# A change to a kernel

A Trainium2 kernel in raw Bass. Each change is traced through the code before it is run; then its result is given, and at the end why.

## The kernel

This version passes the check below. Parts that the changes do not touch are left out, as marked.

~~~python
from contextlib import ExitStack
import numpy as np
import concourse.bass as bass
from concourse import mybir
F32 = mybir.dt.float32
I32 = mybir.dt.int32
U32 = mybir.dt.uint32
ALU = mybir.AluOpType
ACT = mybir.ActivationFunctionType
AX_X = mybir.AxisListType.X
P = 128
EPS = 1e-5
FLT_MAX = float(np.finfo(np.float32).max)
NAN_TO_NUM_INF = 1e4
def gnn_moe_program(nc, x, src, dst, ew, conv, gate_w, gate_b, w1, b1, w2, b2, out):
    N, D = x.shape
    (E,) = src.shape
    NE, _, F = w1.shape
    H = D // P
    TILES = -(-N // P)
    TAIL = N - (TILES - 1) * P
    NPAD = TILES * P
# ... lines 23 to 37 stand in the diff
    ST = ESLOT // P
    ROW = 2 * D + 2
    FAR = 1 << 20
    assert CAP <= ESLOT
    XG = [(0, 6), (6, 12), (12, 18), (18, TILES)]
    h_dram = [nc.dram_tensor(f"h{l}", (N, D), F32, kind="Internal").ap() for l in range(2)]
    ebuf = nc.dram_tensor("expert_rows", (NE * ESLOT, ROW), F32, kind="Internal").ap()
    with ExitStack() as ctx:
        def sb(name, shape, dt=F32):
            return ctx.enter_context(nc.sbuf_tensor(name, shape, dt))
        def sem(name):
# ... lines 49 to 55 stand in the diff
        edges = aggT[:, :, :].rearrange("p h n -> p (h n)")
        GE = GROUPS * P
# ... lines 58 to 82 stand in the diff
        we1 = sb("we1", [P, 2, H, F])
        we2 = sb("we2", [P, 2, FT, D])
        be2 = sb("be2", [1, 2, D])
        st = sb("st", [P, TILES, 6])
        mv = sb("mv", [P, TILES, 2])
        sd = sb("sd", [P, TILES])
        sq = sb("sq", [P, TILES])
        rs = sb("rs", [P, TILES])
        bst = sb("bst", [P, H, NB, 6])
# ... lines 92 to 100 left out
        rank_i = sb("rank_i", [P, NE], I32)
        rank = sb("rank", [P, NE])
        base_i = sb("base_i", [P, NE], I32)
        base = sb("base", [P, NE])
# ... lines 105 to 108 left out
        tok_i = sb("tok_i", [P, TILES], I32)
        tok_f = sb("tok_f", [P, TILES])
# ... lines 111 to 113 left out
        inT = [b[:, FT * ESLOT:(FT + H) * ESLOT].rearrange("p (h s) -> p h s", h=H) for b in (xf, zf)]
        erow = [af[:, i * ST * ROW:(i + 1) * ST * ROW].rearrange("p (s r) -> p s r", s=ST) for i in range(2)]
        yv = af[:, 2 * ST * ROW:2 * ST * ROW + D]
# ... lines 117 to 123 stand in the diff
        meta_in = sem("meta_in")
        small_in = sem("small_in")
        consts = sem("consts")
        pads = sem("pads")
        tail_zero = sem("tail_zero")
        fill_ready = sem("fill_ready")
        filled = sem("filled")
        dve_chain = sem("dve_chain")
        meta_f = sem("meta_f")
        meta_rel = sem("meta_rel")
        pe_meta = sem("pe_meta")
        metaE_done = sem("metaE_done")
        var_ready = sem("var_ready")
        sqrt_done = sem("sqrt_done")
        rows_norm = sem("rows_norm")
        pe_tr = sem("pe_tr")
        tr_out = sem("tr_out")
        pe_h = sem("pe_h")
        h_out = sem("h_out")
        h_stored = sem("h_stored")
        staged = sem("staged")
        pool_go = sem("pool_go")
# ... lines 146 to 151 stand in the diff
        bvar_ready = sem("bvar_ready")
        bsqrt_done = sem("bsqrt_done")
        coef_ready = sem("coef_ready")
        y_out = sem("y_out")
        act_in = sem("act_in")
# ... lines 157 to 170 left out
        in_out = sem("in_out")
# ... lines 172 to 179 left out
        B2, G, B, BNG, BNB = range(5)
        VEC = NE * FT
        def vec(l, which, h=None):
            c = VEC + (l * 5 + which) * H
            return cols[:, c:c + H] if h is None else cols[:, c + h:c + h + 1]
# ... lines 185 to 191 stand in the diff
            xt = x[0:(TILES - 1) * P, :].rearrange("(t p) d -> p t d", p=P)
            for g, (a, b) in enumerate(XG):
                if b == TILES:
                    sp.wait_ge(tail_zero, 1)
                    sp.dma_start(rows[0:TAIL, TILES - 1, D:2 * D], x[(TILES - 1) * P:, :]).then_inc(x_in[g], 16)
                    b -= 1
                sp.dma_start(rows[:, a:b, D:2 * D], xt[:, a:b, :]).then_inc(x_in[g], 16)
            whole, rest = CHUNKS - 1 - (GROUPS - 1) * P, E - (CHUNKS - 1) * P
            sp.wait_ge(meta_zero, 4)
            for ap, to in ((src, metaI[:, 0]), (dst, metaI[:, 1]), (ew, metaF[:, 2])):
                g3, cut = (GROUPS - 1) * P * P, (CHUNKS - 1) * P
# ... lines 203 to 221 stand in the diff
                sp.dma_start(be2[:, e % 2, :], b2[e:e + 1, :]).then_inc(w_in[e % 2], 16)
            for l in range(2):
                ht = h_dram[l][0:(TILES - 1) * P, :].rearrange("(t p) d -> p t d", p=P)
                for a, b in XG:
                    sp.wait_ge(h_out, l * NP + -(-b // 2))
                    if b == TILES:
                        b -= 1
# ... lines 229 to 234 stand in the diff
            for a, b in XG:
                sp.wait_ge(x1_ready, -(-b // 2))
                if b == TILES:
                    b -= 1
                    sp.dma_start(out[b * P:, :], rows[0:TAIL, b, D:2 * D]).then_inc(x1_stored, 16)
                sp.dma_start(ot[:, a:b, :], rows[:, a:b, D:2 * D]).then_inc(x1_stored, 16)
            sp.wait_ge(dispatched, 16 * TILES)
            for e in range(NE):
                if e >= 2:
                    sp.wait_ge(y_ready, ST * (e - 1))
# ... lines 245 to 252 left out
        def _(pool):
# ... lines 254 to 260 left out
            nc.gpsimd.iota(base_i[:, :], [[ESLOT, NE]], base=0, channel_multiplier=0).then_inc(consts, 1)
            nc.gpsimd.iota(tok_i[:, :], [[P, TILES]], base=0, channel_multiplier=1).then_inc(consts, 1)
            nc.gpsimd.memset(ident[:, :], 0.0).then_inc(consts, 1)
            nc.gpsimd.memset(upper[:, :], 1.0).then_inc(consts, 1)
            nc.gpsimd.memset(ones[:, :], 1.0).then_inc(consts, 1)
            pool.wait_ge(consts, 8)
            nc.gpsimd.affine_select(out=ident[:, :], in_=ident[:, :], compare_op=ALU.not_equal, fill=1.0, base=0,
                                    pattern=[[-1, P]], channel_multiplier=1).then_inc(consts, 1)
            nc.gpsimd.affine_select(out=upper[:, :], in_=upper[:, :], compare_op=ALU.is_ge, fill=0.0, base=0,
                                    pattern=[[1, P]], channel_multiplier=-1).then_inc(consts, 1)
# ... lines 271 to 279 stand in the diff
                    for b in range(2):
                        pool.wait_ge(staged, i * 2 + (l * (BLOCKS + 1) + b + 1))
                        pool.sem_inc(pool_go, 1)
                        for k in range(BLOCK):
                            nc.gpsimd.indirect_dma_start(
# ... lines 285 to 290 stand in the diff
                    out=ebuf, out_offset=bass.IndirectOffsetOnAxis(ap=slot_i[:, t:t + 1], axis=0),
                    in_=rows[:, t, :], in_offset=None, bounds_check=NE * ESLOT - 1, oob_is_err=False,
                ).then_inc(dispatched, 16)
            pool.wait_ge(x1_stored, 16 * 5)
            for i in range(NE * ST):
                e, s = divmod(i, ST)
                pool.wait_ge(y_ready, i + 1)
                nc.gpsimd.indirect_dma_start(
                    out=out, out_offset=bass.IndirectOffsetOnAxis(ap=erow[e % 2][:, s, 2 * D:2 * D + 1].bitcast(I32), axis=0),
                    in_=yo[:, i % 4, :], in_offset=None, bounds_check=N - 1, oob_is_err=False,
                ).then_inc(y_sent[i % 4], 16)
# ... lines 302 to 317 stand in the diff
                    a = relT[:, g, :] if k == 1 else metaF[:, k, g, :]
# ... lines 319 to 372 stand in the diff
                pe.wait_ge(act_in, (NB + need) * H)
                if j >= 2:
                    pe.wait_ge(x1_ready, j - 1)
                for k in range(w):
                    for h in range(H):
# ... lines 378 to 385 stand in the diff
                    for h in range(H):
                        nc.tensor.matmul(o, aggT[:, h, (t + k) * P:(t + k + 1) * P], gw[:, h, :], start=(h == 0), stop=False)
                    mm = nc.tensor.matmul(o, ones[0:1, :], gb[:, :], start=False, stop=True)
            mm.then_inc(pe_gate, 1)
            pe.wait_ge(hot_ready, 1)
# ... lines 391 to 404 stand in the diff
                    n = e * FT + f
                    if n >= 3:
                        pe.wait_ge(hid_out, n - 2)
                    for h in range(H):
# ... lines 409 to 414 stand in the diff
                    if n >= 3:
                        pe.wait_ge(y_read, n - 2)
                    o = bank[5 + n % 3][:, 0:D]
                    for f in range(FT):
                        nc.tensor.matmul(o, hid[e % 2][:, f, s * P:(s + 1) * P], we2[:, e % 2, f, :], start=(f == 0), stop=False)
# ... lines 420 to 464 stand in the diff
                    act.wait_ge(coef_ready, 2 * l + k + 1)
                    for n in range(NB * H):
                        j, fo = divmod(n, H)
                        a = zT[:, fo, 512 * j:512 * j + WIDTH[j]]
                        if k == 0:
                            nc.scalar.activation(a, a, ACT.Relu, bias=bof[:, fo:fo + 1], scale=bsc[:, fo:fo + 1]).then_inc(y_out, 1)
                        elif l == 0:
                            nc.scalar.activation(a, a, ACT.Relu, bias=bof[:, fo:fo + 1], scale=bsc[:, fo:fo + 1]).then_inc(act_in, 1)
# ... lines 473 to 480 stand in the diff
                act.wait_ge(pe_in, e + 1)
                if e >= 2:
                    act.wait_ge(pe_y, ST * (e - 1))
                for h in range(H):
                    c = nc.scalar.copy(inT[e % 2][:, h, :], bank[h][:, :])
                c.then_inc(in_out, 1)
                for f in range(FT):
                    n = e * FT + f
                    act.wait_ge(pe_hid, n + 1)
                    nc.scalar.activation(hid[e % 2][:, f, 0:CAP], bank[2 + n % 3][:, 0:CAP], ACT.Relu,
                                         bias=expert_bias(e, f)).then_inc(hid_out, 1)
        @block.vector
        def _(dve):
            chain = [0]
            def then(ins):
# ... lines 496 to 585 stand in the diff
                    then(c)
                    nc.vector.tensor_scalar(bsd[:, :], bmv[:, :, 1], EPS, None, ALU.add).then_inc(bvar_ready, 1)
# ... lines 588 to 591 left out
                    nc.vector.tensor_tensor(bof[:, :], vec(l, (B, BNB)[k]), bms[:, :], ALU.subtract).then_inc(coef_ready, 1)
            dve.wait_ge(coef_ready, 4)
            for n in range(NB * H):
                j, fo = divmod(n, H)
# ... lines 596 to 608 left out
            def each(a):
                return a[:, :].rearrange("p (o e) -> p o e", o=1).broadcast_to([P, TILES, NE])
# ... lines 611 to 659 left out
    conv = []
# ... lines 661 to 681 left out
~~~

## The check

Each version is built for the chip and then run in the instruction-level simulator with its race detector on. The run must end, and the outputs must be finite and agree with the reference within bounds. A version can fail by a data race, a semaphore race, a deadlock, NaN or inf, wrong values, a read of memory that it has not written, or a refusal by the build. The simulator fills memory that was never written with NaN and refuses most reads of bytes that still belong to an earlier tile.

## Change 1, to the kernel above

~~~diff
--- before.py
+++ after.py
@@ -23,15 +23,18 @@
     CHUNKS = -(-E // P)
     GROUPS = -(-CHUNKS // P)
     CROSS = TILES - 1
-    SLOTS = CHUNKS + CROSS
-    BLOCK = 10
-    GROUP = 5
+    BLOCK = 8
+    GROUP = 4
     BODY = 2 * BLOCK
-    ITER = SLOTS // BODY
-    BLOCKS = SLOTS // BLOCK
-    NGROUP = SLOTS // GROUP
-    assert SLOTS % BODY == 0 and H == 2
+    ITER = CHUNKS // BODY
+    BLOCKS = CHUNKS // BLOCK
+    NGROUP = CHUNKS // GROUP
+    XGROUP = CROSS // GROUP
+    assert CROSS <= 24 and 96 + CHUNKS <= 512
+    assert CHUNKS % BODY == 0 and CROSS % GROUP == 0 and H == 2
     NB = -(-N // 512)
+    EARLY = [-(-(CHUNKS * 512 * (j + 1) // N + 10) // BODY) for j in range(NB)]
+    EARLY = [i for i in EARLY if i <= ITER - 3]
     FT = F // P
     CAP = max(1, -(-5 * N // (4 * NE)))
     ESLOT = 512
@@ -49,7 +52,7 @@
             return ctx.enter_context(nc.semaphore(name))
         rows = sb("rows", [P, TILES, ROW])
         xnT = sb("xnT", [P, H, NPAD])
-        aggT = sb("aggT", [P, H, NPAD])
+        aggT = sb("aggT", [P, H, NPAD + P])
         zT = sb("zT", [P, H, NPAD])
         msgs = sb("msgs", [P, BODY, D])
         S = sb("S", [P, 2 * GROUP, P])
@@ -58,25 +61,31 @@
         metaI = edges[:, 0:2 * GE].bitcast(I32).rearrange("p (k g e) -> p k g e", k=2, e=P)
         metaF = edges[:, 2 * GE:5 * GE].rearrange("p (k g e) -> p k g e", k=3, e=P)
         relT = edges[:, 5 * GE:6 * GE].rearrange("p (g e) -> p g e", e=P)
-        metaE = sb("metaE", [P, 3, SLOTS + BLOCK])
+        metaE = sb("metaE", [P, 3, CHUNKS + BLOCK])
+        metaX = sb("metaX", [P, 3, CROSS])
+        idx_x = sb("idx_x", [P, CROSS], I32)
         idx_now = sb("idx_now", [P, 2, BLOCK], I32)
         relw_now = sb("relw_now", [P, 2, 2, BLOCK])
-        offs = sb("offs", [1, SLOTS], I32)
+        offs_f = sb("offs_f", [1, CHUNKS])
+        offs = sb("offs", [1, CHUNKS], I32)
+        late_f = sb("late_f", [1, NB + 1])
+        late_i = sb("late_i", [1, 1], I32)
         iota_i = sb("iota_i", [P, P], I32)
         iota_f = sb("iota_f", [P, P])
         bound_i = sb("bound_i", [P, CROSS], I32)
         bound = sb("bound", [P, CROSS])
-        le_first, gt_first, pick = (
+        gt_first, pick = (
             edges[:, 6 * GE + P + k * GROUPS * CROSS:6 * GE + P + (k + 1) * GROUPS * CROSS].rearrange("p (g u) -> p g u", g=GROUPS)
-            for k in range(3))
-        t0 = sb("t0", [P, GROUPS])
-        t0n = sb("t0n", [P, GROUPS])
+            for k in range(2))
+        nfar = sb("nfar", [P, GROUPS])
         ident = sb("ident", [P, P])
         upper = sb("upper", [P, P])
         ones = sb("ones", [P, P])
         wc = sb("wc", [P, 2, 2, H, D])
         b1row = sb("b1row", [1, 2, D])
         colsrc = edges[:, 6 * GE:6 * GE + P]
+        farW = edges[:, 7 * GE:8 * GE].rearrange("p (g e) -> p g e", e=P)
+        far = edges[:, 8 * GE:9 * GE].rearrange("p (g e) -> p g e", e=P)
         cols = sb("cols", [P, P])
         gw = sb("gw", [P, H, NE])
         gb = sb("gb", [1, NE])
@@ -117,7 +126,7 @@
         ymask = af[:, 2 * ST * ROW + D:2 * ST * ROW + 2 * D]
         ya = af[:, 2 * ST * ROW + 2 * D:2 * ST * ROW + 3 * D]
         yo = msgs[:, 0:4, :]
-        fill = msgs[:, 0:3, :].rearrange("p c d -> p (c d)")[:, 0:ROW]
+        fill = zT[:, 0, 0:ROW]
         bank = [ctx.enter_context(nc.psum_tensor(f"bank{i}", [P, 512], F32)) for i in range(8)]
         x_in = [sem(f"x_in{g}") for g in range(len(XG))]
         meta_zero = sem("meta_zero")
@@ -146,6 +155,14 @@
         got = [sem(f"got{j}") for j in range(BODY)]
         s_ready = sem("s_ready")
         p_ready = sem("p_ready")
+        late_ready = sem("late_ready")
+        pe_far = sem("pe_far")
+        x_got = sem("x_got")
+        x_s = sem("x_s")
+        x_p = sem("x_p")
+        x_acc = sem("x_acc")
+        x_z = sem("x_z")
+        x_zout = sem("x_zout")
         acc_done = sem("acc_done")
         pe_z = sem("pe_z")
         z_out = sem("z_out")
@@ -185,7 +202,7 @@
         PAIRS = [(2 * j, min(2, TILES - 2 * j)) for j in range(-(-TILES // 2))]
         NP = len(PAIRS)
         WIDTH = [min(512, N - 512 * j) for j in range(NB)]
-        ACC = GROUP + SLOTS
+        ACC = GROUP + CHUNKS
         block = ctx.enter_context(nc.Block())
         @block.sync
         def _(sp):
@@ -203,19 +220,6 @@
                 sp.dma_start(to[:, 0:GROUPS - 1, :], ap[0:g3].rearrange("(g c e) -> c g e", c=P, e=P)).then_inc(meta_in, 16)
                 sp.dma_start(to[0:whole, GROUPS - 1, :], ap[g3:cut].rearrange("(c e) -> c e", e=P)).then_inc(meta_in, 16)
                 sp.dma_start(to[whole:whole + 1, GROUPS - 1, 0:rest], ap[cut:E].rearrange("(c e) -> c e", c=1)).then_inc(meta_in, 16)
-            for l in range(2):
-                for k in range(2):
-                    sp.dma_start(wc[:, l, k], conv[l]["w1" if k == 0 else "w2"].rearrange("(h p) n -> p h n", p=P)).then_inc(small_in, 16)
-                sp.dma_start(b1row[:, l, :], conv[l]["b1"].rearrange("(a n) -> a n", a=1)).then_inc(small_in, 16)
-                for k, name in enumerate(("b2", "g", "b", "bng", "bnb")):
-                    r = VEC + (l * 5 + k) * H
-                    sp.dma_start(colsrc[r:r + H, :], conv[l][name].rearrange("(h p) -> h p", p=P)).then_inc(small_in, 16)
-            sp.dma_start(colsrc[0:NE * FT, :], b1.rearrange("e (f p) -> (e f) p", p=P)).then_inc(small_in, 16)
-            sp.dma_start(gw[:, :, :], gate_w.rearrange("(h p) n -> p h n", p=P)).then_inc(small_in, 16)
-            sp.dma_start(gb[:, :], gate_b.rearrange("(a n) -> a n", a=1)).then_inc(small_in, 16)
-            sp.wait_ge(fill_ready, 2)
-            for i in range(NE * ST):
-                sp.dma_start(ebuf[i * P:(i + 1) * P, :], fill).then_inc(filled, 16)
             def load_expert(e):
                 sp.dma_start(we1[:, e % 2], w1[e].rearrange("(h p) f -> p h f", p=P)).then_inc(w_in[e % 2], 16)
                 sp.dma_start(we2[:, e % 2], w2[e].rearrange("(f p) n -> p f n", p=P)).then_inc(w_in[e % 2], 16)
@@ -229,6 +233,9 @@
                         sp.dma_start(h_dram[l][b * P:, :], rows[0:TAIL, b, 0:D]).then_inc(h_stored, 16)
                     sp.dma_start(ht[:, a:b, :], rows[:, a:b, 0:D]).then_inc(h_stored, 16)
                 if l == 0:
+                    sp.wait_ge(fill_ready, 2)
+                    for i in range(NE * ST):
+                        sp.dma_start(ebuf[i * P:(i + 1) * P, :], fill).then_inc(filled, 16)
                     load_expert(0)
                     load_expert(1)
             ot = out[0:(TILES - 1) * P, :].rearrange("(t p) d -> p t d", p=P)
@@ -271,9 +278,9 @@
             nc.gpsimd.memset(fill, 0.0).then_inc(fill_ready, 1)
             pool.wait_ge(fill_ready, 1)
             nc.gpsimd.memset(fill[:, 2 * D:2 * D + 1].bitcast(I32), FAR).then_inc(fill_ready, 1)
-            nc.gpsimd.memset(metaE[:, :, SLOTS:], 0.0).then_inc(pads, 1)
+            nc.gpsimd.memset(metaE[:, :, CHUNKS:], 0.0).then_inc(pads, 1)
             nc.gpsimd.memset(zT[:, :, N:], 0.0).then_inc(pads, 1)
-            pool.wait_ge(filled, 16 * NE * ST)
+            late = None
             for l in range(2):
                 pool.wait_ge(h_stored, 16 * 5 * (l + 1))
                 with pool.Fori(0, ITER, 1) as i:
@@ -285,6 +292,21 @@
                                 out=msgs[:, b * BLOCK + k, :], out_offset=None, in_=h_dram[l],
                                 in_offset=bass.IndirectOffsetOnAxis(ap=idx_now[:, b, k:k + 1], axis=0),
                             ).then_inc(got[b * BLOCK + k], 16)
+                if late is None:
+                    pool.wait_ge(late_ready, 1)
+                    late = pool.value_load(late_i[0:1, 0:1], min_val=0, max_val=E + NB)
+                with pool.If(late > 0):
+                    pool.wait_ge(acc_done, (l + 1) * ACC)
+                    for u in range(CROSS):
+                        if u >= BODY and u % GROUP == 0:
+                            pool.wait_ge(x_acc, l * CROSS + u - BODY + GROUP)
+                        nc.gpsimd.indirect_dma_start(
+                            out=msgs[:, u % BODY, :], out_offset=None, in_=h_dram[l],
+                            in_offset=bass.IndirectOffsetOnAxis(ap=idx_x[:, u:u + 1], axis=0),
+                        ).then_inc(x_got, 16)
+                        if u % GROUP == GROUP - 1:
+                            pool.wait_ge(x_got, 16 * (l * CROSS + u + 1))
+            pool.wait_ge(filled, 16 * NE * ST)
             pool.wait_ge(slots_ready, 1)
             for t in range(TILES):
                 nc.gpsimd.indirect_dma_start(
@@ -302,16 +324,35 @@
         @block.tensor
         def _(pe):
             pe.wait_ge(consts, 10)
-            def rows_to_T(n, col0):
-                for j, (t, w) in enumerate(PAIRS):
-                    pe.wait_ge(rows_norm, n * TILES + t + w)
-                    if j >= 2:
-                        pe.wait_ge(tr_out, n * NP + j - 1)
+            def rows_to_T(n, j):
+                t, w = PAIRS[j]
+                pe.wait_ge(rows_norm, n * TILES + t + w)
+                if j >= 2:
+                    pe.wait_ge(tr_out, n * NP + j - 1)
+                for h in range(H):
+                    for k in range(w):
+                        mm = nc.tensor.transpose(bank[6 + j % 2][:, h * 256 + k * P:h * 256 + (k + 1) * P],
+                                                 rows[:, t + k, h * P:(h + 1) * P], ident[:, :])
+                mm.then_inc(pe_tr, 1)
+            def h_rows(l, j):
+                t, w = PAIRS[j]
+                if l == 0:
+                    pe.wait_ge(tr_out, j + 1)
+                else:
+                    pe.wait_ge(act_in, min(NB, -(-(t + w) * P // 512)) * H)
+                if j >= 2:
+                    pe.wait_ge(h_out, l * NP + j - 1)
+                for k in range(w):
+                    o = bank[4 + j % 2][:, k * D:(k + 1) * D]
                     for h in range(H):
-                        for k in range(w):
-                            mm = nc.tensor.transpose(bank[col0 + j % 2][:, h * 256 + k * P:h * 256 + (k + 1) * P],
-                                                     rows[:, t + k, h * P:(h + 1) * P], ident[:, :])
-                    mm.then_inc(pe_tr, 1)
+                        nc.tensor.matmul(o, (xnT, zT)[l][:, h, (t + k) * P:(t + k + 1) * P], wc[:, l, 0, h, :], start=(h == 0), stop=False)
+                    mm = nc.tensor.matmul(o, ones[0:1, :], b1row[:, l, :], start=False, stop=True)
+                mm.then_inc(pe_h, 1)
+            def z_block(j, fo, b):
+                for h in range(H):
+                    mm = nc.tensor.matmul(bank[b][:, 0:WIDTH[j]], wc[:, l, 1, h, fo * P:(fo + 1) * P],
+                                          aggT[:, h, 512 * j:512 * j + WIDTH[j]], start=(h == 0), stop=(h == H - 1))
+                return mm
             pe.wait_ge(meta_rel, 1)
             for k in range(3):
                 for g in range(GROUPS):
@@ -319,54 +360,74 @@
                     mm = nc.tensor.transpose(bank[k][:, g * P:(g + 1) * P], a, ident[:, :])
             for k in range(3):
                 for g in range(GROUPS):
-                    mm = nc.tensor.matmul(bank[3][:, k * 32:k * 32 + CROSS], metaF[:, k, g, :], pick[:, g, :],
+                    a = farW[:, g, :] if k == 2 else metaF[:, k, g, :]
+                    mm = nc.tensor.matmul(bank[3][:, k * 32:k * 32 + CROSS], a, pick[:, g, :],
                                           start=(g == 0), stop=(g == GROUPS - 1))
             for g in range(GROUPS):
-                mm = nc.tensor.matmul(bank[4][0:1, g * P:(g + 1) * P], t0n[:, g:g + 1], ident[:, :], start=True, stop=True)
+                nc.tensor.matmul(bank[3][0:1, 24:25], nfar[:, g:g + 1], ones[:, 0:1], start=(g == 0), stop=(g == GROUPS - 1))
+            for g in range(GROUPS):
+                nc.tensor.matmul(bank[3][0:1, 96 + g * P:min(96 + (g + 1) * P, 512)], metaF[:, 1, g, 0:1], ident[:, 0:min(P, CHUNKS - g * P)], start=True, stop=True)
             pe.wait_ge(small_in, 16 * 19)
-            mm = nc.tensor.transpose(bank[5][:, 0:P], colsrc, ident[:, :])
-            mm.then_inc(pe_meta, 1)
-            rows_to_T(0, 6)
+            nc.tensor.transpose(bank[5][:, 0:P], colsrc, ident[:, :]).then_inc(pe_meta, 1)
+            for j in range(NP + 2):
+                if j < NP:
+                    rows_to_T(0, j)
+                if j == 2:
+                    pe.wait_ge(metaE_done, 4)
+                if j >= 2:
+                    h_rows(0, j - 2)
+            late = None
             for l in range(2):
-                srcT = xnT if l == 0 else zT
-                for j, (t, w) in enumerate(PAIRS):
-                    if l == 0:
-                        pe.wait_ge(tr_out, j + 1)
-                    else:
-                        pe.wait_ge(act_in, min(NB, (t + w) * P // 512 + 1 if ((t + w) * P) % 512 else (t + w) * P // 512) * H)
-                    if j >= 2:
-                        pe.wait_ge(h_out, l * NP + j - 1)
-                    if j == 0:
-                        pe.wait_ge(metaE_done, 5)
-                    for k in range(w):
-                        o = bank[j % 2][:, k * D:(k + 1) * D]
-                        for h in range(H):
-                            nc.tensor.matmul(o, srcT[:, h, (t + k) * P:(t + k + 1) * P], wc[:, l, 0, h, :], start=(h == 0), stop=False)
-                        mm = nc.tensor.matmul(o, ones[0:1, :], b1row[:, l, :], start=False, stop=True)
-                    mm.then_inc(pe_h, 1)
-                pe.wait_ge(h_out, (l + 1) * NP)
-                with pe.Fori(0, ITER, 1) as i:
-                    for q in range(4):
-                        pe.wait_ge(s_ready, i * 4 + (l * (NGROUP + 1) + q + 1))
-                        pe.wait_ge(acc_done, i * (4 * GROUP) + (l * ACC + q * GROUP))
+                if l:
+                    for j in range(NP):
+                        h_rows(1, j)
+                for n, (a, b) in enumerate(zip([0] + EARLY, EARLY + [ITER])):
+                    with pe.Fori(a, b, 1) as i:
+                        for q in range(4):
+                            pe.wait_ge(s_ready, i * 4 + (l * (NGROUP + 1) + q + 1))
+                            pe.wait_ge(acc_done, i * (4 * GROUP) + (l * ACC + q * GROUP))
+                            for k in range(GROUP):
+                                j = q * GROUP + k
+                                pe.wait_ge(got[j], i * 16 + 16 * (l * ITER + 1))
+                                o = bank[2 * (q % 2) + k // 2]
+                                for h in range(H):
+                                    mm = nc.tensor.matmul(o[:, (k % 2) * 256 + h * P:(k % 2) * 256 + (h + 1) * P],
+                                                          msgs[:, j, h * P:(h + 1) * P], S[:, (q % 2) * GROUP + k, :],
+                                                          start=True, stop=True)
+                            mm.then_inc(p_ready, 1)
+                    if b < ITER:
+                        pe.wait_ge(acc_done, l * ACC + GROUP + b * BODY)
+                        for fo in range(H):
+                            if n >= 2:
+                                pe.wait_ge(z_out, l * NB * H + (n - 2) * H + fo + 1)
+                            z_block(n, fo, 4 + (n * H + fo) % 4).then_inc(pe_z, 1)
+                if late is None:
+                    pe.wait_ge(late_ready, 1)
+                    late = pe.value_load(late_i[0:1, 0:1], min_val=0, max_val=E + NB)
+                pe.wait_ge(acc_done, (l + 1) * ACC)
+                with pe.If(late > 0):
+                    for g in range(XGROUP):
+                        pe.wait_ge(x_s, l * XGROUP + g + 1)
+                        pe.wait_ge(x_got, 16 * (l * CROSS + (g + 1) * GROUP))
+                        if g:
+                            pe.wait_ge(x_acc, l * CROSS + g * GROUP)
                         for k in range(GROUP):
-                            j = q * GROUP + k
-                            pe.wait_ge(got[j], i * 16 + 16 * (l * ITER + 1))
-                            o = bank[3 * (q % 2) + k // 2]
+                            u = g * GROUP + k
                             for h in range(H):
-                                mm = nc.tensor.matmul(o[:, (k % 2) * 256 + h * P:(k % 2) * 256 + (h + 1) * P],
-                                                      msgs[:, j, h * P:(h + 1) * P], S[:, (q % 2) * GROUP + k, :],
-                                                      start=True, stop=True)
-                        mm.then_inc(p_ready, 1)
-                pe.wait_ge(acc_done, (l + 1) * ACC)
-                for n in range(NB * H):
-                    j, fo = divmod(n, H)
-                    if n >= 8:
-                        pe.wait_ge(z_out, l * NB * H + n - 7)
-                    for h in range(H):
-                        mm = nc.tensor.matmul(bank[n % 8][:, 0:WIDTH[j]], wc[:, l, 1, h, fo * P:(fo + 1) * P],
-                                              aggT[:, h, 512 * j:512 * j + WIDTH[j]], start=(h == 0), stop=(h == H - 1))
-                    mm.then_inc(pe_z, 1)
+                                mm = nc.tensor.matmul(bank[k // 2][:, (k % 2) * 256 + h * P:(k % 2) * 256 + (h + 1) * P],
+                                                      msgs[:, u % BODY, h * P:(h + 1) * P], S[:, k, :], start=True, stop=True)
+                        mm.then_inc(x_p, 1)
+                    pe.wait_ge(x_acc, (l + 1) * CROSS)
+                    pe.wait_ge(z_out, l * NB * H + len(EARLY) * H)
+                    for n in range(len(EARLY) * H):
+                        if n:
+                            pe.wait_ge(x_zout, l * len(EARLY) * H + n)
+                        z_block(n // H, n % H, 4).then_inc(x_z, 1)
+                    pe.wait_ge(x_zout, (l + 1) * len(EARLY) * H)
+                for n in range(len(EARLY) * H, NB * H):
+                    if n >= 4:
+                        pe.wait_ge(z_out, l * NB * H + n - 3)
+                    z_block(n // H, n % H, 4 + n % 4).then_inc(pe_z, 1)
                 pe.wait_ge(z_out, (l + 1) * NB * H)
             for j, (t, w) in enumerate(PAIRS):
                 need = min(NB, -(-(t + w) * P // 512))
@@ -378,8 +439,13 @@
                         mm = nc.tensor.transpose(bank[j % 2][:, k * D + h * P:k * D + (h + 1) * P],
                                                  zT[:, h, (t + k) * P:(t + k + 1) * P], ident[:, :])
                 mm.then_inc(pe_back, 1)
-            rows_to_T(1, 6)
-            for j, (t, w) in enumerate(PAIRS):
+            for j in range(NP + 2):
+                if j < NP:
+                    rows_to_T(1, j)
+                if j < 2:
+                    continue
+                j -= 2
+                t, w = PAIRS[j]
                 pe.wait_ge(tr_out, NP + j + 1)
                 for k in range(w):
                     o = bank[2][:, (t + k) * NE:(t + k + 1) * NE]
@@ -391,14 +457,14 @@
             hots = hot[:, :, :].rearrange("p t e -> p (t e)")
             nc.tensor.matmul(bank[3][:, 0:TILES * NE], upper[:, :], hots, start=True, stop=True)
             nc.tensor.matmul(bank[4][:, 0:TILES * NE], ones[:, :], hots, start=True, stop=True).then_inc(pe_rank, 1)
-            for e in range(NE):
+            def expert_in(e):
                 pe.wait_ge(erow_in[e % 2], 16 * (e // 2 + 1))
-                if e >= 1:
-                    pe.wait_ge(in_out, e)
                 for h in range(H):
                     for s in range(ST):
                         mm = nc.tensor.transpose(bank[h][:, s * P:(s + 1) * P], erow[e % 2][:, s, h * P:(h + 1) * P], ident[:, :])
                 mm.then_inc(pe_in, 1)
+            expert_in(0)
+            for e in range(NE):
                 pe.wait_ge(in_out, e + 1)
                 pe.wait_ge(w_in[e % 2], 48 * (e // 2 + 1))
                 for f in range(FT):
@@ -409,6 +475,8 @@
                         mm = nc.tensor.matmul(bank[2 + n % 3][:, 0:CAP], we1[:, e % 2, h, f * P:(f + 1) * P], inT[e % 2][:, h, 0:CAP],
                                               start=(h == 0), stop=(h == H - 1))
                     mm.then_inc(pe_hid, 1)
+                if e + 1 < NE:
+                    expert_in(e + 1)
                 pe.wait_ge(hid_out, (e + 1) * FT)
                 for s in range(ST):
                     n = e * ST + s
@@ -420,45 +488,91 @@
                     nc.tensor.matmul(o, ones[0:1, :], be2[:, e % 2, :], start=False, stop=True).then_inc(pe_y, 1)
         @block.scalar
         def _(act):
-            def layernorm_sqrt(n):
-                act.wait_ge(var_ready, n + 1)
-                nc.scalar.activation(sq[:, :], sd[:, :], ACT.Sqrt).then_inc(sqrt_done, 1)
-            def T_out(n, to, col0):
-                for j, (t, w) in enumerate(PAIRS):
-                    act.wait_ge(pe_tr, n * NP + j + 1)
-                    nc.scalar.copy(to[:, :, t * P:(t + w) * P],
-                                   bank[col0 + j % 2][:, :].rearrange("p (h n) -> p h n", h=H)[:, :, 0:w * P]).then_inc(tr_out, 1)
+            def layernorm_sqrt(n, g):
+                a, b = XG[g]
+                act.wait_ge(var_ready, n * len(XG) + g + 1)
+                nc.scalar.activation(sq[:, a:b], sd[:, a:b], ACT.Sqrt).then_inc(sqrt_done, 1)
+            def T_out(n, to, j):
+                t, w = PAIRS[j]
+                act.wait_ge(pe_tr, n * NP + j + 1)
+                nc.scalar.copy(to[:, :, t * P:(t + w) * P],
+                               bank[6 + j % 2][:, :].rearrange("p (h n) -> p h n", h=H)[:, :, 0:w * P]).then_inc(tr_out, 1)
+            def h_rows_out(l, j):
+                t, w = PAIRS[j]
+                act.wait_ge(pe_h, l * NP + j + 1)
+                nc.scalar.activation(rows[:, t:t + w, 0:D], bank[4 + j % 2][:, 0:w * D].rearrange("p (t d) -> p t d", t=w),
+                                     ACT.Relu).then_inc(h_out, 1)
+            def z_out_block(j, fo, b):
+                return nc.scalar.activation(zT[:, fo, 512 * j:512 * j + WIDTH[j]], bank[b][:, 0:WIDTH[j]], ACT.Identity,
+                                            bias=vec(l, B2, fo))
+            def norm_pairs(n, each):
+                layernorm_sqrt(n, 0)
+                for g in range(len(XG)):
+                    if g + 1 < len(XG):
+                        layernorm_sqrt(n, g + 1)
+                    for j in range(XG[g][0] // 2, -(-XG[g][1] // 2)):
+                        each(j)
             def stage(b, c0):
                 nc.scalar.copy(idx_now[:, b, :], metaE[:, 0, bass.ds(c0, BLOCK)])
                 nc.scalar.copy(relw_now[:, b, :, :], metaE[:, 1:3, bass.ds(c0, BLOCK)]).then_inc(staged, 1)
+            act.wait_ge(meta_zero, 4)
+            for l in range(2):
+                for k in range(2):
+                    act.dma_start(wc[:, l, k], conv[l]["w1" if k == 0 else "w2"].rearrange("(h p) n -> p h n", p=P)).then_inc(small_in, 16)
+                act.dma_start(b1row[:, l, :], conv[l]["b1"].rearrange("(a n) -> a n", a=1)).then_inc(small_in, 16)
+                for k, name in enumerate(("b2", "g", "b", "bng", "bnb")):
+                    r = VEC + (l * 5 + k) * H
+                    act.dma_start(colsrc[r:r + H, :], conv[l][name].rearrange("(h p) -> h p", p=P)).then_inc(small_in, 16)
+            act.dma_start(colsrc[0:NE * FT, :], b1.rearrange("e (f p) -> (e f) p", p=P)).then_inc(small_in, 16)
+            act.dma_start(gw[:, :, :], gate_w.rearrange("(h p) n -> p h n", p=P)).then_inc(small_in, 16)
+            act.dma_start(gb[:, :], gate_b.rearrange("(a n) -> a n", a=1)).then_inc(small_in, 16)
             act.wait_ge(meta_in, 16 * 9)
             nc.scalar.copy(metaF[:, 0:2], metaI[:, :]).then_inc(meta_f, 1)
-            layernorm_sqrt(0)
-            act.wait_ge(pe_meta, 1)
-            act.wait_ge(pads, 2)
-            for k in range(3):
-                nc.scalar.copy(metaE[:, k, 0:CHUNKS], bank[k][:, 0:CHUNKS]).then_inc(metaE_done, 1)
-            nc.scalar.copy(cols[:, :], bank[5][:, 0:P]).then_inc(metaE_done, 1)
-            T_out(0, xnT, 6)
+            def first_pair(j):
+                if j == 0:
+                    act.wait_ge(pe_meta, 1)
+                    act.wait_ge(pads, 1)
+                    for k in range(3):
+                        nc.scalar.copy(metaE[:, k, 0:CHUNKS], bank[k][:, 0:CHUNKS]).then_inc(metaE_done, 1)
+                    nc.scalar.copy(cols[:, :], bank[5][:, 0:P]).then_inc(metaE_done, 1)
+                T_out(0, xnT, j)
+                if j >= 2:
+                    h_rows_out(0, j - 2)
+            norm_pairs(0, first_pair)
+            h_rows_out(0, NP - 2)
+            h_rows_out(0, NP - 1)
+            late = None
             for l in range(2):
-                for j, (t, w) in enumerate(PAIRS):
-                    act.wait_ge(pe_h, l * NP + j + 1)
-                    nc.scalar.activation(rows[:, t:t + w, 0:D], bank[j % 2][:, 0:w * D].rearrange("p (t d) -> p t d", t=w),
-                                         ACT.Relu).then_inc(h_out, 1)
+                if l:
+                    for j in range(NP):
+                        h_rows_out(1, j)
                 act.wait_ge(metaE_done, 5)
                 stage(0, 0)
                 stage(1, BLOCK)
-                with act.Fori(0, ITER - 1, 1) as i:
-                    for b in range(2):
-                        act.wait_ge(acc_done, i * BODY + (l * ACC + GROUP + (b + 1) * BLOCK))
-                        stage(b, i * BODY + (b + 2) * BLOCK)
+                ends = [e + 1 for e in EARLY]
+                for n, (a, b) in enumerate(zip([0] + ends, ends + [ITER - 1])):
+                    with act.Fori(a, b, 1) as i:
+                        for k in range(2):
+                            act.wait_ge(acc_done, i * BODY + (l * ACC + GROUP + (k + 1) * BLOCK))
+                            stage(k, i * BODY + (k + 2) * BLOCK)
+                    if n < len(EARLY):
+                        if n == 0 and l == 0:
+                            act.wait_ge(filled, 16 * NE * ST)
+                        for fo in range(H):
+                            act.wait_ge(pe_z, l * NB * H + n * H + fo + 1)
+                            z_out_block(n, fo, 4 + (n * H + fo) % 4).then_inc(z_out, 1)
                 act.wait_ge(acc_done, l * ACC + GROUP + (BLOCKS - 1) * BLOCK)
-                stage(0, SLOTS)
-                for n in range(NB * H):
-                    j, fo = divmod(n, H)
+                stage(0, CHUNKS)
+                if late is None:
+                    act.wait_ge(late_ready, 1)
+                    late = act.value_load(late_i[0:1, 0:1], min_val=0, max_val=E + NB)
+                with act.If(late > 0):
+                    for n in range(len(EARLY) * H):
+                        act.wait_ge(x_z, l * len(EARLY) * H + n + 1)
+                        z_out_block(n // H, n % H, 4).then_inc(x_zout, 1)
+                for n in range(len(EARLY) * H, NB * H):
                     act.wait_ge(pe_z, l * NB * H + n + 1)
-                    nc.scalar.activation(zT[:, fo, 512 * j:512 * j + WIDTH[j]], bank[n % 8][:, 0:WIDTH[j]], ACT.Identity,
-                                         bias=vec(l, B2, fo)).then_inc(z_out, 1)
+                    z_out_block(n // H, n % H, 4 + n % 4).then_inc(z_out, 1)
                 for k in range(2):
                     act.wait_ge(bvar_ready, 2 * l + k + 1)
                     nc.scalar.activation(bsq[:, :], bsd[:, :], ACT.Sqrt).then_inc(bsqrt_done, 1)
@@ -473,8 +587,7 @@
                         else:
                             act.wait_ge(res_mul, n + 1)
                             nc.scalar.activation(a, a, ACT.Relu, bias=bof[:, fo:fo + 1]).then_inc(act_in, 1)
-            layernorm_sqrt(1)
-            T_out(1, aggT, 6)
+            norm_pairs(1, lambda j: T_out(1, aggT, j))
             act.wait_ge(lg_ready, 1)
             nc.scalar.activation(ex[:, :, :], lg[:, :, :], ACT.Exp).then_inc(exp_done, 1)
             for e in range(NE):
@@ -496,90 +609,130 @@
                 chain[0] += 1
                 ins.then_inc(dve_chain, 1)
                 dve.wait_ge(dve_chain, chain[0])
-            def layernorm(n, arrived):
-                for t in range(TILES):
-                    arrived(t)
-                    c = nc.vector.bn_stats(st[:, t, :], rows[:, t, D:2 * D])
+            def layernorm(n, arrived, between=lambda: None):
+                def normed(g):
+                    a, b = XG[g]
+                    dve.wait_ge(sqrt_done, n * len(XG) + g + 1)
+                    then(nc.vector.reciprocal(rs[:, a:b], sq[:, a:b]))
+                    for t in range(a, b):
+                        nc.vector.tensor_scalar(rows[:, t, 0:D], rows[:, t, D:2 * D], mv[:, t, 0:1], rs[:, t:t + 1],
+                                                ALU.subtract, ALU.mult).then_inc(rows_norm, 1)
+                for g, (a, b) in enumerate(XG):
+                    for t in range(a, b):
+                        arrived(t)
+                        c = nc.vector.bn_stats(st[:, t, :], rows[:, t, D:2 * D])
+                    then(c)
+                    for t in range(a, b):
+                        c = nc.vector.bn_aggr(mv[:, t, :], st[:, t, :])
+                    then(c)
+                    nc.vector.tensor_scalar(sd[:, a:b], mv[:, a:b, 1], EPS, None, ALU.add).then_inc(var_ready, 1)
+                    if g == 0:
+                        between()
+                    else:
+                        normed(g - 1)
+                normed(len(XG) - 1)
+            nc.vector.memset(rows[:, TILES - 1, D:2 * D], 0.0).then_inc(tail_zero, 1)
+            def edges_prepared():
+                dve.wait_ge(consts, 10)
+                nc.vector.tensor_copy(iota_f[:, :], iota_i[:, :])
+                nc.vector.tensor_copy(rank[:, :], rank_i[:, :])
+                nc.vector.tensor_copy(base[:, :], base_i[:, :])
+                nc.vector.tensor_copy(tok_f[:, :], tok_i[:, :])
+                nc.vector.tensor_copy(rows[:, :, 2 * D].bitcast(I32), tok_i[:, :])
+                then(nc.vector.tensor_copy(bound[:, :], bound_i[:, :]))
+                dve.wait_ge(meta_f, 1)
+                for g in range(GROUPS):
+                    nc.vector.tensor_scalar(gt_first[:, g, :], bound[:, :], metaF[:, 1, g, 0:1], None, ALU.is_gt)
+                    c = nc.vector.tensor_scalar(relT[:, g, :], metaF[:, 1, g, :], metaF[:, 1, g, 0:1], None, ALU.subtract)
                 then(c)
-                for t in range(TILES):
-                    c = nc.vector.bn_aggr(mv[:, t, :], st[:, t, :])
-                then(c)
-                nc.vector.tensor_scalar(sd[:, :], mv[:, :, 1], EPS, None, ALU.add).then_inc(var_ready, 1)
-                dve.wait_ge(sqrt_done, n + 1)
-                then(nc.vector.reciprocal(rs[:, :], sq[:, :]))
-                for t in range(TILES):
-                    nc.vector.tensor_scalar(rows[:, t, 0:D], rows[:, t, D:2 * D], mv[:, t, 0:1], rs[:, t:t + 1],
-                                            ALU.subtract, ALU.mult).then_inc(rows_norm, 1)
-            nc.vector.memset(rows[:, TILES - 1, D:2 * D], 0.0).then_inc(tail_zero, 1)
-            dve.wait_ge(consts, 10)
-            nc.vector.tensor_copy(iota_f[:, :], iota_i[:, :])
-            nc.vector.tensor_copy(rank[:, :], rank_i[:, :])
-            nc.vector.tensor_copy(base[:, :], base_i[:, :])
-            nc.vector.tensor_copy(tok_f[:, :], tok_i[:, :])
-            nc.vector.tensor_copy(rows[:, :, 2 * D].bitcast(I32), tok_i[:, :])
-            then(nc.vector.tensor_copy(bound[:, :], bound_i[:, :]))
-            dve.wait_ge(meta_f, 1)
-            for g in range(GROUPS):
-                nc.vector.tensor_scalar(le_first[:, g, :], bound[:, :], metaF[:, 1, g, 0:1], None, ALU.is_le)
-                c = nc.vector.tensor_scalar(gt_first[:, g, :], bound[:, :], metaF[:, 1, g, 0:1], None, ALU.is_gt)
-            then(c)
-            for g in range(GROUPS):
-                nc.vector.scalar_tensor_tensor(out=pick[:, g, :], in0=bound[:, :], scalar=metaF[:, 1, g, P - 1:P],
-                                               in1=gt_first[:, g, :], op0=ALU.is_le, op1=ALU.mult)
-            then(nc.vector.tensor_reduce(t0[:, :], le_first[:, :, :], AX_X, ALU.add))
-            then(nc.vector.tensor_scalar(t0n[:, :], t0[:, :], float(P), None, ALU.mult))
-            for g in range(GROUPS):
-                c = nc.vector.tensor_scalar(relT[:, g, :], metaF[:, 1, g, :], t0n[:, g:g + 1], None, ALU.subtract)
-            c.then_inc(meta_rel, 1)
-            seen = [0]
+                for g in range(GROUPS):
+                    nc.vector.scalar_tensor_tensor(out=pick[:, g, :], in0=bound[:, :], scalar=metaF[:, 1, g, P - 1:P],
+                                                   in1=gt_first[:, g, :], op0=ALU.is_le, op1=ALU.mult)
+                nc.vector.tensor_scalar(farW, metaF[:, 2], 0.0, None, ALU.not_equal)
+                then(nc.vector.tensor_scalar(far, relT, float(P), None, ALU.is_ge))
+                then(nc.vector.tensor_tensor(farW, farW, far, ALU.mult))
+                then(nc.vector.tensor_reduce(nfar[:, :], farW, AX_X, ALU.add))
+                nc.vector.tensor_tensor(farW, metaF[:, 2], far, ALU.mult).then_inc(meta_rel, 1)
             def x_arrived(t):
                 g = next(g for g, (a, b) in enumerate(XG) if a <= t < b)
                 if XG[g][0] == t:
                     dve.wait_ge(x_in[g], 32 if XG[g][1] == TILES else 16)
-            layernorm(0, x_arrived)
+            layernorm(0, x_arrived, edges_prepared)
             dve.wait_ge(pe_meta, 1)
             dve.wait_ge(metaE_done, 4)
-            dve.wait_ge(pads, 2)
-            nc.vector.tensor_copy(metaE[:, 0, CHUNKS:SLOTS], bank[3][:, 0:CROSS])
-            nc.vector.tensor_tensor(metaE[:, 1, CHUNKS:SLOTS], bank[3][:, 32:32 + CROSS], bound[:, :], ALU.subtract)
-            nc.vector.tensor_copy(metaE[:, 2, CHUNKS:SLOTS], bank[3][:, 64:64 + CROSS])
-            nc.vector.tensor_copy(offs[:, 0:CHUNKS], bank[4][0:1, 0:CHUNKS])
-            nc.vector.tensor_copy(offs[:, CHUNKS:], bound[0:1, :]).then_inc(metaE_done, 1)
+            nc.vector.tensor_copy(idx_x[:, :], bank[3][:, 0:CROSS])
+            nc.vector.tensor_tensor(metaX[:, 1, :], bank[3][:, 32:32 + CROSS], bound[:, :], ALU.subtract)
+            nc.vector.tensor_copy(metaX[:, 2, :], bank[3][:, 64:64 + CROSS])
+            nc.vector.tensor_copy(late_f[:, NB:], bank[3][0:1, 24:25])
+            nc.vector.tensor_copy(offs[:, :], bank[3][0:1, 96:96 + CHUNKS])
+            nc.vector.tensor_copy(offs_f[:, :], bank[3][0:1, 96:96 + CHUNKS]).then_inc(metaE_done, 1)
+            dve.wait_ge(metaE_done, 5)
+            nc.vector.memset(late_f[:, len(EARLY):NB], 0.0)
+            for j, i in enumerate(EARLY):
+                c = nc.vector.tensor_scalar(late_f[:, j:j + 1], offs_f[:, i * BODY:i * BODY + 1], 512.0 * (j + 1), None, ALU.is_lt)
+            then(c)
+            then(nc.vector.tensor_reduce(late_f[:, 0:1], late_f[:, :], AX_X, ALU.add))
+            nc.vector.tensor_copy(late_i[:, :], late_f[:, 0:1]).then_inc(late_ready, 1)
+            dve.wait_ge(late_ready, 1)
+            late = dve.value_load(late_i[0:1, 0:1], min_val=0, max_val=E + NB)
             def build_S(half, q):
                 b, c0 = (q // 2) % 2, (q % 2) * GROUP
                 for k in range(GROUP):
                     c = nc.vector.tensor_scalar(S[:, half * GROUP + k, :], iota_f[:, :], relw_now[:, b, 0, c0 + k:c0 + k + 1],
                                                 relw_now[:, b, 1, c0 + k:c0 + k + 1], ALU.is_equal, ALU.mult)
                 c.then_inc(s_ready, 1)
+            def stats(j, fo):
+                return nc.vector.bn_stats(bst[:, fo, j, :], zT[:, fo, 512 * j:512 * j + WIDTH[j]])
             for l in range(2):
                 if l:
                     dve.wait_ge(pe_z, l * NB * H)
                 nc.vector.memset(aggT[:, :, :], 0.0).then_inc(acc_done, GROUP)
                 dve.wait_ge(staged, l * (BLOCKS + 1) + 1)
                 build_S(0, 0)
-                with dve.Fori(0, ITER, 1) as i:
-                    for q in range(4):
-                        dve.wait_ge(p_ready, i * 4 + (l * NGROUP + q))
-                        if q % 2:
-                            dve.wait_ge(staged, i * 2 + (l * (BLOCKS + 1) + (q + 1) // 2 + 1))
-                        build_S((q + 1) % 2, q + 1)
-                        _, at = nc.values_load_multi_w_load_instructions(
-                            offs[0:1, bass.ds(i * BODY + q * GROUP, GROUP)], engines=[mybir.EngineType.DVE],
-                            min_val=0, max_val=NPAD - P, skip_runtime_bounds_check_because="multiples of 128 counted from the tiles")
-                        dve.wait_ge(p_ready, i * 4 + (l * NGROUP + q + 1))
+                ends = [e + 2 for e in EARLY]
+                for n, (a, b) in enumerate(zip([0] + ends, ends + [ITER])):
+                    with dve.Fori(a, b, 1) as i:
+                        for q in range(4):
+                            dve.wait_ge(p_ready, i * 4 + (l * NGROUP + q))
+                            if q % 2:
+                                dve.wait_ge(staged, i * 2 + (l * (BLOCKS + 1) + (q + 1) // 2 + 1))
+                            build_S((q + 1) % 2, q + 1)
+                            _, at = nc.values_load_multi_w_load_instructions(
+                                offs[0:1, bass.ds(i * BODY + q * GROUP, GROUP)], engines=[mybir.EngineType.DVE],
+                                min_val=0, max_val=N - 1, skip_runtime_bounds_check_because="dst lies in [0, N)")
+                            dve.wait_ge(p_ready, i * 4 + (l * NGROUP + q + 1))
+                            for k in range(GROUP):
+                                dve.wait_ge(acc_done, i * BODY + (l * ACC + GROUP + q * GROUP + k))
+                                a = aggT[:, :, bass.ds(at[k], P)]
+                                o = bank[2 * (q % 2) + k // 2][:, (k % 2) * 256:(k % 2 + 1) * 256].rearrange("p (h n) -> p h n", h=H)
+                                nc.vector.tensor_tensor(a, a, o, ALU.add).then_inc(acc_done, 1)
+                    if n < len(EARLY):
+                        for fo in range(H):
+                            dve.wait_ge(z_out, l * NB * H + n * H + fo + 1)
+                            stats(n, fo)
+                with dve.If(late > 0):
+                    dve.wait_ge(acc_done, (l + 1) * ACC)
+                    for g in range(XGROUP):
+                        if g:
+                            dve.wait_ge(x_p, l * XGROUP + g)
                         for k in range(GROUP):
-                            dve.wait_ge(acc_done, i * BODY + (l * ACC + GROUP + q * GROUP + k))
-                            a = aggT[:, :, bass.ds(at[k], P)]
-                            o = bank[3 * (q % 2) + k // 2][:, (k % 2) * 256:(k % 2 + 1) * 256].rearrange("p (h n) -> p h n", h=H)
-                            nc.vector.tensor_tensor(a, a, o, ALU.add).then_inc(acc_done, 1)
+                            u = g * GROUP + k
+                            c = nc.vector.tensor_scalar(S[:, k, :], iota_f[:, :], metaX[:, 1, u:u + 1], metaX[:, 2, u:u + 1],
+                                                        ALU.is_equal, ALU.mult)
+                        c.then_inc(x_s, 1)
+                        dve.wait_ge(x_p, l * XGROUP + g + 1)
+                        for k in range(GROUP):
+                            u = g * GROUP + k
+                            a = aggT[:, :, (u + 1) * P:(u + 2) * P]
+                            o = bank[k // 2][:, (k % 2) * 256:(k % 2 + 1) * 256].rearrange("p (h n) -> p h n", h=H)
+                            nc.vector.tensor_tensor(a, a, o, ALU.add).then_inc(x_acc, 1)
+                    for n in range(len(EARLY) * H):
+                        dve.wait_ge(x_zout, l * len(EARLY) * H + n + 1)
+                        stats(n // H, n % H)
                 for k in range(2):
-                    for n in range(NB * H):
-                        j, fo = divmod(n, H)
-                        if k == 0:
-                            dve.wait_ge(z_out, l * NB * H + n + 1)
-                        else:
-                            dve.wait_ge(y_out, l * NB * H + n + 1)
-                        c = nc.vector.bn_stats(bst[:, fo, j, :], zT[:, fo, 512 * j:512 * j + WIDTH[j]])
+                    for n in range(0 if k else len(EARLY) * H, NB * H):
+                        dve.wait_ge(y_out if k else z_out, l * NB * H + n + 1)
+                        c = stats(n // H, n % H)
                     then(c)
                     for fo in range(H):
                         c = nc.vector.bn_aggr(bmv[:, fo, :], bst[:, fo, :, :].rearrange("p j s -> p (j s)"))
~~~

### Trace

1. The diff, in order.
 - Constants: BLOCK 8, GROUP 4, BODY 16; loops run over CHUNKS; EARLY, XGROUP and two asserts are new.
 - Buffers: `aggT` gains P columns; metaX, idx_x, offs_f, late_f, late_i, nfar, farW and far appear; `fill` moves from `msgs` to `zT`.
 - Semaphores late_ready and x_* appear.
 - SP: small loads move to ACT; ebuf fills move after the layer-0 h stores.
 - Pool: `filled` wait moved; a late block under `If` is added.
 - PE: h rows interleaved on banks 4/5, products on banks 0-3, early z blocks on banks 4-7, late block, `expert_in` prefetch.
 - ACT and DVE: grouped layernorm, split loops, early z and stats, late blocks; `pads` wait becomes 1 on ACT and vanishes on DVE.

2. Shapes. The asserts need CHUNKS % 16 == 0, CROSS % 4 == 0 and CROSS <= 24; the old one needed (CHUNKS + CROSS) % 20 == 0. N and E are not printed. CHUNKS=416 with CROSS=24 fits both: 416/16=26, 440/20=22, 96+416=512. The offset matmul writes `96 + g * P:min(96 + (g + 1) * P, 512)` from `ident[:, 0:min(P, CHUNKS - g * P)]`: at g=3 this is 480:512, 32 columns, against 416-384=32. A CHUNKS of 400 would mismatch, but the 512 in the assert suits 416. That set is used below as an assumption: TILES=25, N about 3100, NB=7, ITER=26.

3. Overlays in `edges`. GE=512. `pick` ends at 3072+128+2*4*24=3392, below farW at 3584; far ends at 4608, below 2*(3200+128)=6656. farW and far are fully written by DVE before use. colsrc loads on ACT wait `meta_zero` 4. The layer-0 `aggT` memset follows DVE's wait on `pe_meta`, whose transpose is last on PE. It closes.

4. Bank 3. Crosses occupy 0:24, 32:56, 64:88; the count column 24; offsets 96:512. Each start..stop group finishes before the next start, so clearing the bank's written bits harms none, as the Trainium skill's PSUM page describes. DVE reads it before `metaE_done` 5; PE rewrites bank 3 only after `s_ready`, later on DVE. Closed.

5. Small loads: 2*(2+1+5)+3=19, matching `16 * 19`. ACT starts them before waiting `meta_in`, whose loads SP issues independently. No cycle.

6. Layernorm groups. DVE does stats 0, `edges_prepared` (needs `meta_f`, given by ACT before `norm_pairs`), stats 1, then `normed(0)` on sqrt_done 1. ACT does sqrt 0, sqrt 1, pairs 0-2. PE at j=2 waits metaE_done 4, which ACT gives in `first_pair(0)`. h_rows(0,0) needs tr_out 1. Bank 5 held colsrc; metaE_done 4 covers its read. The last pairs are drained by `h_rows_out(0, NP - 2)` and NP - 1. No deadlock.

7. Was the removed `pe.wait_ge(h_out, (l + 1) * NP)` needed? Products wait `got`, whose gathers follow `h_stored` 16*5*(l+1), and those stores follow every h_out. Early z in banks 4/5 comes later still. Covered.

8. Split loops. EARLY[0]=ceil((416*512/3100+10)/16)=5; the last kept is 23=ITER-3. PE splits at e, ACT at e+1, DVE at e+2. First split, e=5: PE waits acc_done GROUP+80, iterations 0-4, then posts pe_z 1,2 and goes on. ACT finishes i=5 with staged 2+12=14, then waits pe_z, already coming. DVE in iteration 6, q=3, wants staged 12+2+1=15, given by ACT's i=6 after z_out and acc_done for half of iteration 6. At n=2, PE waits z_out of n=0, drained near iteration 6. Last: ends 24 < 25 on ACT and 25 < 26 on DVE, and stage(0, CHUNKS) makes 2+50+1=53=BLOCKS+1. No cycle.

9. Does an early z read aggT columns being added to? z_block 0 reads columns 0:512; later adds go to `bass.ds(at[k], P)` with at >= offs[80]. Either that is >= 512, or `late_f` counts a late block and it is recomputed. The ten-chunk margin is about 75 nodes, so for evenly drawn dst no such late block is counted. The highest window ends at N-1+128, within NPAD+P, so the wider aggT closes bounds.

10. Far edges. An edge with dst >= first+128 in tile T has T*P > first and T*P <= last, so `pick` selects its chunk and farW carries only far weights; near edges go in the main product. Nothing is counted twice. With `late` 0, all engines skip alike after late_ready 1; with it positive, x_s, x_got, x_p and x_acc advance by 6, 24*16, 6 and 24 per layer, matching the offsets. Balanced.

11. Banks 4-7 for z. Early block m=n*H+fo waits z_out m-3, the block four earlier; the tail waits z_out n-3 likewise. The late redo uses bank 4 with x_zout. Layer 1 starts after z_out NB*H. Closed.

12. `fill` in zT. Pool writes columns 0:514; the fill DMAs read them; ACT waits `filled` before its first zT write (n == 0, l == 0). SP issues fills before load_expert, needing only fill_ready and h_out. Good.

13. zT tail. Pool's `memset(zT[:, :, N:], 0.0)` posts the second pads increment, and now nobody waits for 2. Readers are h_rows(1) and the back transposes on PE. The memset stands before pool's h_stored wait and the gathers; PE waited on their `got` long before. Is that an order? The gather's SWDGE work follows the memset on Pool's FIFO queue, although the Trainium skill's GPSIMD page warns that consecutive Pool instructions are no barrier between cores. A whole layer of gathers separates them; it remains the weakest link, not an established failure. The pads 1 wait is met by the earlier metaE memset on the same queue.

14. Expert prefetch. expert_in(e+1) rewrites banks 0/1 after in_out e+1 was awaited at the loop head; the erow load for e+1 needs y_ready ST*e, of experts already issued. No cycle. The `msgs` and S buffers shrink more than the new tiles add.

15. Weighing: no certain fault follows. Riskiest are the unawaited zT tail, ordered only through Pool's queue and `got`, and early z reads beside dynamic adds. The forecast is a pass, with a data race the main alternative.

Verdict before the run: it passes the check (chance of passing: 66 in 100).

### Result

The version failed with a data race.

~~~text
RaceCondition: Single-core race (core 0)
READ(zT) without proper synchronization with prior op WRITE(zT) which is Pool instruction #23, but this READ is only synchronized with Pool instructions through #22.
Prior Instruction I-218 :  PL Memset out=[dt.float32@zT_set+3125:[[6400, 128], [3200, 2], [1, 75]]] mode=Const constant=0  update:S[pads]++1
Current Instruction I-1699 :  PE Matmult wait:S[h_out]>=24 out=[dt.float32@bank4_set:[[512, 128], [1, 256]]] in=[dt.float32@wc_set+1024:[[2048, 128], [1, 256]], dt.float32@zT_set+3072:[[6400, 128], [1, 128]]] start_tensor_calc=True stop_tensor_calc=False tile_size=(128, 128) tile_position=(0, 0) 
~~~

## Trying a fix

Step 13 found it. Pool I-218, the `pads` memset of `zT[:, :, N:]` at column 3125, races with PE I-1699, `h_rows(1, 12)`, reading columns 3072 to 3199 after `h_out` 24. PE needs `pads` 2 before `h_rows(1, j)`; its later tail transposes are then covered too.

~~~diff
--- before.py
+++ after.py
@@ -380,4 +380,5 @@
             for l in range(2):
                 if l:
+                    pe.wait_ge(pads, 2)
                     for j in range(NP):
                         h_rows(1, j)
~~~

The wait orders the second Pool memset before every PE read of the `zT` tail. Both `pads` increments precede Pool's first `h_stored` wait, so the count of 2 is reached without PE and no cycle arises; ACT may keep its wait for 1, which the `metaE` memset meets. The message lies in layer 1, so layer 0's splits got that far. A fault hidden in the residual, expert prefetch or overlays remains possible, but none was found. Chance of passing: 85 in 100.

The patched version passed the check.

The pass confirms that a PE wait for the second `pads` increment orders the memset before the reported read; on a chip the patched version was not run. It cures the fault. PE gives up only running `h_rows(1, 0)` to `h_rows(1, 11)` ahead of that memset, whose tail they do not read. ACT's `pads` wait in `first_pair`, raised to 2, was another place. Layer 0's `h_rows` keep their freedom.

## Why change 1 failed

The rule is that a read on one engine of another engine's write needs a wait, or a draining barrier, that covers the write itself. The completion of a gather issued later on Pool's queue does not report an earlier memset that Pool had neither waited for nor drained: by the Trainium skill's GPSIMD page, an instruction's completion gates what waits on its semaphore and does not hold back the next Pool instruction.

Before the change, ACT and DVE both waited for `pads` 2 and then raised `metaE_done`, on which PE waited for 5 before its first h rows.

Chip harm is unclear. A whole layer of gathers normally separates the two, but no wait in the printed code rules out a core that still lags in the memset. Stale pad columns reach only pad rows of the h product, and only `rows[0:TAIL, ...]` is stored to `h_dram`. Where the pads go after the back transposes is not fully printed.

The trace in hindsight. Step 13 reached the exact place: "nobody waits for 2". It then let the pair go because "PE waited on their `got` long before" and "A whole layer of gathers separates them". That took elapsed time and Pool's FIFO as order, in the same step that cited the warning against it. A gather's `got` reports the gather's data.

What would have shown the fault is to follow the old chain from `pads` to PE through `metaE_done` and ask which link still carries the second increment. The diff left none. Step 15 repeated the error by calling the tail "ordered only through Pool's queue and `got`".

Step 2's assumed N of about 3100 is 3125 by the message (offset 3125, 75 columns up to 3200). With CHUNKS still assumed 416, the last kept EARLY entry is ceil((floor(416 * 512 * 5 / 3125) + 10) / 16) = ceil(350 / 16) = 22, not step 8's 23. The no-cycle finding there does not depend on it.

To carry over. When a change lowers or removes a wait on a counting semaphore, list every write behind each count and find the wait that still covers it before its reader. A later Pool gather's completion does not cover an earlier Pool memset that Pool had neither waited for nor drained.
